# A change to a kernel

A Trainium2 kernel in raw Bass. Each change is traced through the code before it is run; then its result is given, and at the end why.

## The inputs

From the reference program:

~~~python
kernel_name = 'mk_conv_preact_d1_conv_nchw256_r2_33fb9d'
_drawn_inputs = setup_inputs
def setup_inputs(seed: int=0):
    np.random.seed(seed)
    _w = jnp.asarray
    def _rec_inputs():
        import jax
        import jax.numpy as jnp
        _gk = jax.random.key(seed)
        x = -0.0003929 + 0.9999 * jax.random.normal(jax.random.fold_in(_gk, 1), (32, 128, 32, 32), jnp.float32)
        return x
    x = _rec_inputs()
    def _L0_conv_setup():
        import jax, jax.numpy as jnp
        import numpy as np
        KERNEL = 3
        PAD = KERNEL // 2
        def cal_wfft_ortho(weight, n, cout, cin):
            nf = n // 2 + 1
            vfft = jnp.fft.rfft2(weight, s=(n, n), norm='ortho')
            vfft = jnp.transpose(vfft, (2, 3, 0, 1))
            vH = jnp.conj(jnp.swapaxes(vfft, -1, -2))
            wfft = vH @ vfft
            perturb_ratio = 1e-05
            eps = jnp.mean(jnp.diagonal(wfft, axis1=-2, axis2=-1), axis=-1) * perturb_ratio
            m = wfft.shape[-1]
            wfft = wfft + eps[..., None, None] * jnp.eye(m, dtype=wfft.dtype)
            N = vfft.shape[-2]
            I = jnp.eye(N, dtype=wfft.dtype)
            ortho = I - 2.0 * (vfft @ jnp.linalg.solve(wfft, vH))
            ortho = ortho[:, :, :cout, :cin]
            return ortho.reshape(n * nf, cout, cin)
        key = jax.random.key(seed)
        k1, k2, k3 = jax.random.split(key, 3)
        B, C, H = (32, 128, 32)
        x = jax.random.normal(k1, (B, C, H, H), dtype=jnp.float32)
        weight = jax.random.normal(k2, (C, C - 1, KERNEL, KERNEL), dtype=jnp.float32) * 0.05
        bias = jax.random.normal(k3, (C,), dtype=jnp.float32) * 0.01
        return {'x': x, 'weight': weight, 'bias': bias}
    _L0_conv_all = _L0_conv_setup()
    _L0_conv_in = {k: v for k, v in _L0_conv_all.items() if k in ('weight', 'bias')}
    del _L0_conv_all
    return {'x': x, 'L0_conv_weight': _L0_conv_in['weight'], 'L0_conv_bias': _L0_conv_in['bias']}
def setup_inputs(seed=0):
    import zlib
    import numpy as np
    out = dict(_drawn_inputs(seed))
    spreads = {}
    factors = {}
    for name, (base, spread) in spreads.items():
        noise = np.random.default_rng([zlib.crc32(name.encode()), seed]).standard_normal(out[name].shape)
        drawn = base * np.exp(spread * noise) if base else spread * noise
        out[name] = jnp.asarray(drawn.astype(out[name].dtype))
    for name, factor in factors.items():
        out[name] = (out[name] * factor).astype(out[name].dtype)
    return out
~~~

## The kernel

This version passes the check below. Parts that the changes do not touch are left out, as marked.

~~~python
import numpy as np
import concourse.bass as bass
from concourse import mybir
from contextlib import ExitStack
F32 = mybir.dt.float32
I32 = mybir.dt.int32
ALU = mybir.AluOpType
ACT = mybir.ActivationFunctionType
AX = mybir.AxisListType
P = 128
NB, C, CI, H = 32, 128, 127, 32
HW = H * H
N = H + 2
BATCHES, QUADS, G = 5, 29, 4
FB = QUADS * G
NF = BATCHES * 2 * FB
B = 16
NP = C // B
COLS = C + NB
HALF = NB // 2
ROWC = 2 * FB
SP_ = 32
GROUPS = [(s, min(3, QUADS - s)) for s in range(0, QUADS, 3)]
NG = len(GROUPS)
SHIFTS = [(a, b) for a in range(-2, 3) for b in range(-2, 3) if (a, b) != (0, 0)] + [(0, 0)]
ND = len(SHIFTS)
TRI = [sum(C - B * r for r in range(p)) for p in range(NP + 1)]
# ... lines 28 to 31 left out
HC = 3
FT_W = 8 * NK2 + 4 * N + 4 * H + HC * H
CONST_AT, CONST_W = {}, 0
for _name, _w in [("ident", P), ("turn", P), ("avg", P), ("trace", P), ("group", G), ("ngroup", G),
                  ("eblock", B), ("eye", B), ("unit", 2 * B), ("tri", B * B)]:
    CONST_AT[_name] = (CONST_W, _w)
    CONST_W += _w
def frequencies():
    f = [(k1, k2) for k2 in list(range(1, N // 2)) for k1 in range(N)]
    f += [(k1, k2) for k2 in (0, N // 2) for k1 in range(N // 2 + 1)]
    return np.array(f).reshape(BATCHES, G, QUADS, 2).transpose(0, 2, 1, 3)
def fourier_tables():
    t = 2 * np.pi / N
    k2s = np.array(K2S)
    hh, ww, k1 = np.arange(H), np.arange(H), np.arange(N)
# ... lines 47 to 51 left out
    ch, sh = np.cos(t * hh[:, None] * k1[None]), np.sin(t * hh[:, None] * k1[None])
    for j in range(4):
        f1[j, :, j, :, 0], f1[j, :, j, :, 1] = cw, -sw
    for j in range(2):
        f2[j, 0, :, j, 0], f2[j, 0, :, j, 1] = ch, -sh
        f2[j, 1, :, j, 0], f2[j, 1, :, j, 1] = sh, ch
    i1[0, 0, :, 0], i1[0, 1, :, 0] = ch.T, -sh.T
    i1[0, 0, :, 1], i1[0, 1, :, 1] = sh.T, ch.T
# ... lines 60 to 62 left out
    i1[1, 0, :, 0], i1[1, 1, :, 0] = half[:, None] * ch.T, -half[:, None] * sh.T
# ... lines 64 to 74 left out
def tables():
# ... lines 76 to 79 left out
    coef = np.zeros((BATCHES, 8, QUADS, 4, G, 2))
    for n in range(ND):
        coef[:, n % 8, :, n // 8, :, 0] = np.cos(pd[..., n])
        coef[:, n % 8, :, n // 8, :, 1] = -np.sin(pd[..., n])
    coef = np.repeat(coef[:, :, None], B, axis=2).reshape(BATCHES, P, QUADS * 4 * G * 2)
    epsc = np.cos(pd).transpose(2, 0, 1, 3)
    epsc = np.repeat(epsc, NB, axis=0).reshape(P, BATCHES * QUADS * ND)
# ... lines 87 to 89 left out
    c["ident"] = np.eye(P)
# ... lines 91 to 98 left out
    c["eblock"] = (i[:, None] % B == np.arange(B)[None]) & (ri[:, None] == 0)
    c["eye"] = i[:, None] % B == np.arange(B)[None]
    unit = np.zeros((P, 2 * B))
    unit[:, 0] = 1
    c["unit"] = unit
# ... lines 104 to 107 left out
def spread(ap, axis, n):
    a = ap.unsqueeze(axis)
    shape = list(a.shape)
    shape[axis] = n
    return a.to_broadcast(shape)
def build(nc, x, w, bias, fourier, coef, epsc, const, out):
    ctx = ExitStack()
    with ctx:
        arena = ctx.enter_context(nc.sbuf_tensor("arena", [P, 53100], F32))
        psum = [ctx.enter_context(nc.psum_tensor(f"bank{i}", [P, 512], F32)) for i in range(8)]
        shift_mats = nc.dram_tensor("shift_mats", (ND, C, C), F32).ap()
        xhat = nc.dram_tensor("xhat", (BATCHES, NP, P, 2 * QUADS * HALF), F32).ap()
        yhat = nc.dram_tensor("yhat", (2, NFREQ, NB * C), F32).ap()
        class Carve:
            def __init__(self, at):
                self.at = at
            def __call__(self, *shape):
                n = int(np.prod(shape))
# ... lines 126 to 135 left out
        K = {n: consts[:, a:a + wd] for n, (a, wd) in CONST_AT.items()}
        bias_t = keep(1)
        gn_scale, gn_shift = keep(NB), keep(NB)
        eps_all = keep(BATCHES * QUADS)
        terms = keep(4, TRI[NP])
        BASE = keep.at
        unit = K["unit"].rearrange("p (r i) -> p r i", r=2)
# ... lines 143 to 145 left out
        shift_sb = a(ND, C)
        diag = a(ND, C)
        diag_sum, e_d = a(ND), a(ND)
        eps_tab = a(BATCHES * QUADS, ND)
        eps_prod = a(BATCHES * QUADS, ND)
        with ExitStack() as es:
            sem = lambda n: es.enter_context(nc.semaphore(n))
            s_const, s_w, s_tab, s_wt, s_wt_copied, s_a, s_a_copied = map(
                sem, ["s_const", "s_w", "s_tab", "s_wt", "s_wt_copied", "s_a", "s_a_copied"])
            s_chain, s_diag, s_trace, s_shift, s_ad_out, s_terms, s_zero = map(
                sem, ["s_chain", "s_diag", "s_trace", "s_shift", "s_ad_out", "s_terms", "s_zero"])
            per = 4
            nbank = (ND + per - 1) // per
            with nc.Block() as block:
                @block.sync
                def _(sp):
                    sp.dma_start(w_sb, w).then_inc(s_w, 16)
                    sp.dma_start(consts, const).then_inc(s_const, 16)
                    sp.dma_start(bias_t, bias).then_inc(s_const, 16)
                    sp.dma_start(eps_tab, epsc.rearrange("p (a b) -> p a b", b=ND)).then_inc(s_tab, 16)
                    sp.wait_ge(s_shift, 1)
                    sp.dma_start(shift_mats.rearrange("d i j -> i d j"), shift_sb).then_inc(s_ad_out, 16)
                    sp.wait_ge(s_ad_out, 16)
# ... lines 169 to 180 stand in the diff
                @block.tensor
                def _(pe):
                    pe.wait_ge(s_w, 16)
                    pe.wait_ge(s_const, 32)
                    for t in range(9):
                        ins = pe.transpose(psum[t // 4][0:CI, (t % 4) * C:(t % 4) * C + C],
                                           w_sb.rearrange("o (c t) -> o c t", t=9)[:, :, t], K["ident"])
                    ins.then_inc(s_wt, 1)
                    pe.wait_ge(s_wt_copied, 1)
                    for n, (d1, d2) in enumerate(SHIFTS):
                        if n % per == 0 and n // per >= 2:
                            pe.wait_ge(s_a_copied, n // per - 1)
                        pairs = [(a1, a2) for a1 in range(3) for a2 in range(3)
                                 if 0 <= a1 - d1 < 3 and 0 <= a2 - d2 < 3]
                        for m, (a1, a2) in enumerate(pairs):
                            ins = pe.matmul(psum[4 + (n // per) % 2][:, (n % per) * C:(n % per) * C + C],
                                            w_t[0:CI, 3 * a1 + a2, :], w_t[0:CI, 3 * (a1 - d1) + a2 - d2, :],
                                            start=m == 0, stop=m == len(pairs) - 1)
                        if n % per == per - 1 or n == ND - 1:
                            ins.then_inc(s_a, 1)
                    pe.wait_ge(s_diag, 1)
                    pe.matmul(psum[3][:, 0:ND], K["trace"], diag_sum, start=True, stop=True).then_inc(s_trace, 1)
                @block.scalar
                def _(act):
                    act.wait_ge(s_wt, 1)
                    for bank in range(3):
                        n = min(4, 9 - 4 * bank)
                        ins = act.copy(w_t[0:CI, 4 * bank:4 * bank + n, :],
                                       psum[bank][0:CI, 0:n * C].rearrange("p (t c) -> p t c", c=C))
                    ins.then_inc(s_wt_copied, 1)
                    for g in range(nbank):
                        n = min(per, ND - per * g)
                        act.wait_ge(s_a, g + 1)
                        act.copy(shift_sb[:, per * g:per * g + n, :],
                                 psum[4 + g % 2][:, 0:n * C].rearrange("p (t c) -> p t c", c=C)).then_inc(s_a_copied, 1)
                @block.vector
                def _(dve):
                    n = [0]
                    def link(ins):
                        n[0] += 1
                        ins.then_inc(s_chain, 1)
                        dve.wait_ge(s_chain, n[0])
                    ident_d = spread(K["ident"], 1, ND)
                    dve.wait_ge(s_const, 32)
                    dve.wait_ge(s_a_copied, nbank)
                    link(dve.tensor_tensor(diag, shift_sb, ident_d, ALU.mult))
                    dve.tensor_reduce(diag_sum, diag, AX.X, ALU.add).then_inc(s_diag, 1)
                    dve.wait_ge(s_trace, 1)
                    link(dve.tensor_copy(e_d, psum[3][:, 0:ND]))
                    link(dve.tensor_tensor(diag, ident_d, spread(e_d, 2, C), ALU.mult))
                    dve.tensor_tensor(shift_sb, shift_sb, diag, ALU.add).then_inc(s_shift, 1)
                    dve.wait_ge(s_tab, 16)
                    link(dve.tensor_tensor(eps_prod, eps_tab, spread(e_d, 1, BATCHES * QUADS), ALU.mult))
                    dve.tensor_reduce(eps_all, eps_prod, AX.X, ALU.add)
# ... lines 235 to 246 left out
        TA, S1, TB, S2 = [psum[0:2], psum[2:4], psum[4:6], psum[6:8]]
        with ExitStack() as es:
# ... lines 249 to 254 left out
            with nc.Block() as block:
                @block.sync
                def _(sp):
                    for h in range(2):
                        for q in range(4):
                            if h:
                                sp.wait_ge(s_ta, 2 * (4 * q + 4))
                            sp.dma_start(x_half[:, 4 * q:4 * q + 4, :],
                                         x[h * HALF + 4 * q:h * HALF + 4 * q + 4].rearrange("b c n -> c b n")).then_inc(s_x[q], 16)
                        if h == 0:
                            sp.dma_start(tab, fourier).then_inc(s_tab, 16)
                    for h in range(2):
                        sp.wait_ge(s_s2_cp, 3 * (h + 1) * HALF)
                        for p in range(NP):
                            for bt in range(BATCHES):
                                for r in range(2):
                                    src = xs[p * B:p * B + B, r, bt * FB:(bt + 1) * FB, :].rearrange(
                                        "i (g s) b -> i g (s b)", g=G)
                                    dst = xhat[bt, p, :, h * QUADS * HALF:(h + 1) * QUADS * HALF].rearrange(
                                        "(g r i) n -> i g r n", i=B, r=2)[:, :, r, :]
                                    sp.dma_start(dst, src).then_inc(s_stored, 16)
                    sp.wait_ge(s_stored, 16 * NP * BATCHES * 2 * 2)
                @block.scalar
                def _(act):
                    def copy_a(c):
                        if c >= 2:
                            act.wait_ge(s_s1, 3 * (c - 1))
                        for j in range(2):
                            act.wait_ge(s_ta, 2 * c + j + 1)
                            act.copy(x_t[:, c % 2, 4 * j:4 * j + 4, :],
                                     TA[j][:, :].rearrange("p (k c) -> p k c", c=C)).then_inc(s_ta_cp, 1)
                    def copy_1(c):
                        if c >= 2:
                            act.wait_ge(s_tb, 3 * (c - 1))
                        for j in range(3):
# ... lines 290 to 292 left out
                            act.copy(along_w[:, c % 2, :, 12 * j:12 * j + 4 * n],
# ... lines 294 to 303 left out
                def _(pe):
                    def tr_a(c):
                        pe.wait_ge(s_norm, c + 1)
                        for j in range(2):
                            if c:
                                pe.wait_ge(s_ta_cp, 2 * (c - 1) + j + 1)
                            for k in range(4 * j, 4 * j + 4):
                                ins = pe.transpose(TA[j][:, (k % 4) * C:(k % 4) * C + C],
                                                   x_half[:, c % HALF, k * P:k * P + P], K["ident"])
# ... lines 313 to 323 left out
                    def tr_b(c):
                        pe.wait_ge(s_s1_cp, 3 * c + 3)
                        for j in range(3):
# ... lines 327 to 329 left out
                            for i in range(3):
                                kp = 3 * j + i
                                ins = pe.transpose(TB[u % 2][:, i * C:i * C + C],
                                                   along_w[:, c % 2, 4 * kp:4 * kp + 4, :].rearrange("p a b -> p (a b)"), K["ident"])
# ... lines 334 to 344 left out
                    for h in range(2):
# ... lines 346 to 348 left out
                        pe.matmul(psum[6][:, 0:HALF], K["avg"], mv[:, :, 0], start=True, stop=True).then_inc(s_mean, 1)
                        pe.wait_ge(s_sq, h + 1)
                        pe.matmul(psum[7][:, 0:HALF], K["avg"], sq, start=True, stop=True).then_inc(s_vg, 1)
# ... lines 352 to 365 left out
                def _(dve):
                    cnt = [0]
                    def link(ins):
                        cnt[0] += 1
                        ins.then_inc(s_chain, 1)
                        dve.wait_ge(s_chain, cnt[0])
                    def norm(c):
                        dve.tensor_scalar(x_half[:, c % HALF, :], x_half[:, c % HALF, :], gn_scale[:, c:c + 1],
                                          gn_shift[:, c:c + 1], ALU.mult, ALU.add).then_inc(s_norm, 1)
# ... lines 375 to 382 left out
                    def copy_2(c):
                        for j in range(3):
                            u = 3 * c + j
                            dve.wait_ge(s_s2, u + 1)
                            ps = S2[u % 2][:, 0:12 * N].rearrange("p (k r n) -> p r k n", r=2, n=N)
                            m = 6 if j < 2 else 4
                            ins = dve.tensor_copy(
                                xs[:, :, 6 * j * N:(6 * j + m) * N, c % HALF].rearrange("p r (k n) -> p r k n", n=N),
                                ps[:, :, 0:m, :])
                            if j == 2:
                                ins = dve.tensor_copy(
                                    xs[:, :, (NK2 - 2) * N:, c % HALF].rearrange("p r (k n) -> p r k n", k=2),
                                    ps[:, :, m:, 0:N // 2 + 1])
                            ins.then_inc(s_s2_cp, 1)
                    for h in range(2):
# ... lines 398 to 402 left out
                        link(ins)
# ... lines 404 to 408 left out
                        link(dve.tensor_tensor(sq, psum[6][:, 0:HALF], mv[:, :, 0], ALU.subtract))
                        link(dve.tensor_tensor(sq, sq, sq, ALU.mult))
                        dve.tensor_tensor(sq, sq, mv[:, :, 1], ALU.add).then_inc(s_sq, 1)
                        dve.wait_ge(s_vg, h + 1)
                        link(dve.tensor_scalar(var_g, psum[7][:, 0:HALF], 1e-5, None, ALU.add))
                        dve.reciprocal(r0, var_g).then_inc(s_r0, 1)
                        dve.wait_ge(s_r0, h + 1)
                        dve.wait_ge(s_y0, h + 1)
                        link(dve.reciprocal(ry, y0))
                        link(dve.tensor_tensor(ry, ry, r0, ALU.mult))
                        link(dve.tensor_tensor(ry, ry, y0, ALU.add))
                        link(dve.tensor_scalar(gn_scale[:, hs], ry, 0.5, None, ALU.mult))
                        dve.scalar_tensor_tensor(gn_shift[:, hs], psum[6][:, 0:HALF], -1.0, gn_scale[:, hs],
                                                 ALU.mult, ALU.mult).then_inc(s_gn, 1)
                        dve.wait_ge(s_gn, h + 1)
                        if h:
                            dve.wait_ge(s_stored, 16 * NP * BATCHES * 2)
# ... lines 426 to 436 left out
        U = a(QUADS, NP, COLS)
        Uf = U.rearrange("p s q c -> p s (q c)")
        rhs = a(2, QUADS, HALF)
        coef_t = a(QUADS, 32)
        phase = a(2, 4, P)
        bdp = [a(18 * P) for _ in range(2)]
        bdl = a(2, 3, P)
        cd = a(2, 3, P)
        ce = a(32, SP_)
        dt = a(B, SP_)
        R = a(B, 2, B)
        prod = a(2, B * 2 * B)
        E = prod.rearrange("p a (b c) -> p (a b) c", c=32)
        ys = bdl.rearrange("p a b c -> p (a b c)")[:, 0:4 * C].rearrange("p (a r c) -> p a r c", a=2, r=2)
        eps_b = a(QUADS)
# ... lines 452 to 459 stand in the diff
        def k_of(p, g):
            return p * NG + g
        def col_of(p, k):
            lo = B * (p - 1)
            return Uf[:, :, lo:lo + (COLS - B) * k].rearrange("p s (q c) -> p s q c", c=COLS - B)[:, :, :, 0:B]
        def rhs_cols():
            lo = C - B
            return Uf[:, :, lo:lo + (COLS - B) * NP].rearrange("p s (q c) -> p s q c", c=COLS - B)[:, :, :, 0:NB]
        sem_names = ["coef_in", "phase_made", "m_done", "m_copied", "rhs_in", "rhs_set", "zeroed", "ident_set",
                     "turned_l", "turned_p", "turned_r", "bdl_im", "bdl_re", "bdp_im", "bdp_re", "bdr_im", "bdr_re",
                     "part_done", "part_copied", "last_done", "added", "chain", "d0_read", "cd_made", "u_done",
                     "u_copied", "y_done", "y_copied", "eps_set", "y_out0", "y_out1"]
        with ExitStack() as es:
            S = {n: es.enter_context(nc.semaphore(n)) for n in sem_names}
            nums = [v.num for v in S.values()]
            assert max(nums) - min(nums) == len(nums) - 1
            with nc.Fori(0, BATCHES) as bt:
                with nc.Block() as block:
                    @block.sync
                    def _(sp):
                        sp.dma_start(coef_t, coef[bass.ds(bt, 1), :, :].rearrange(
                            "a p (s n) -> p (a s) n", n=32)).then_inc(S["coef_in"], 16)
                        for p in range(NP):
                            if p:
                                sp.wait_ge(S["rhs_set"], p)
                            sp.dma_start(rhs, xhat[bass.ds(bt, 1), p, :, :].rearrange(
                                "a p (h s b) -> p (a h) s b", h=2, s=QUADS)).then_inc(S["rhs_in"], 16)
                        for s in range(QUADS):
                            sp.wait_ge(S["y_copied"], s + 1)
                            for r in range(2):
                                rows = yhat[r].rearrange("(a g s) (b c) -> a g s b c", a=BATCHES, g=G, c=C)
                                sp.dma_start(rows[bass.ds(bt, 1), :, s].rearrange("a g b c -> (a g) b c"),
                                             ys[:, s % 2, r, :]).then_inc(S[f"y_out{s % 2}"], 16)
                        sp.wait_ge(S["y_out0"], 32 * ((QUADS + 1) // 2))
                        sp.wait_ge(S["y_out1"], 32 * (QUADS // 2))
                    @block.gpsimd
                    def _(pool):
                        def phases(m):
                            for s in range(QUADS):
                                k = m * QUADS + s
                                if k >= 2:
                                    pool.wait_ge(S["m_done"], k - 1)
                                pool.tensor_tensor(phase[:, k % 2, :, :].rearrange("p a (b c) -> p (a b) c", c=B),
                                                   spread(coef_t[:, s, :], 2, B), spread(K["eye"], 1, 32),
                                                   ALU.mult).then_inc(S["phase_made"], 1)
# ... lines 505 to 518 stand in the diff
                        set_rhs(1)
                        phases(1)
                        for p in range(1, NP):
                            for g, (s, n) in enumerate(GROUPS):
                                j = k_of(p - 1, g)
                                pool.wait_ge(S["u_copied"], j + 1)
                                if j >= 2:
                                    pool.wait_ge(S["last_done"], j - 1)
                                v = bdl[:, j % 2, 0:n, :].rearrange("p s (g r m) -> p s g r m", g=G, r=2)
                                pool.tensor_tensor(v[:, :, :, 0, :], spread(U[:, s:s + n, p - 1, 0:B], 2, G),
                                                   spread(spread(K["ngroup"], 1, n), 3, B), ALU.mult).then_inc(S["bdl_re"], 1)
                            pool.wait_ge(S["added"], p * NG)
                            set_ident(p)
                            if p == 1:
                                phases(2)
                            if p + 1 == NP:
                                continue
                            set_rhs(p + 1)
                            k = p
                            for g, (s, n) in enumerate(GROUPS):
# ... lines 539 to 542 left out
                                for t in range(n):
                                    ins = pool.tensor_tensor(
                                        v[:, t, :, :, 0, :], spread(col_of(p + 1, k)[:, s + t], 2, G),
                                        spread(spread(K["ngroup"], 1, k), 3, B), ALU.mult)
                                ins.then_inc(S["bdp_re"], 1)
                        for s in range(QUADS):
                            if s % 3 == 0:
                                pool.wait_ge(S["u_copied"], k_of(NP - 1, s // 3) + 1)
# ... lines 551 to 554 left out
                            v = bdp[s % 2][:, 0:NP * 2 * P].rearrange("p (q r g m) -> p q r g m", q=NP, r=2, g=G)
                            pool.tensor_tensor(v[:, :, 0, :, :], spread(rhs_cols()[:, s], 2, G),
                                               spread(spread(K["group"], 1, NP), 3, NB), ALU.mult).then_inc(S["bdr_re"], 1)
                    @block.tensor
                    def _(pe):
                        def form(m):
                            lo, hi = TRI[M_PASSES[m][0]], TRI[M_PASSES[m][1]]
                            for s in range(QUADS):
                                k = m * QUADS + s
# ... lines 564 to 566 left out
                                for ch in range(4):
                                    ins = pe.matmul(psum[6 + k % 2][:, 0:hi - lo], phase[:, k % 2, ch, :],
                                                    terms[:, ch, lo:hi], start=ch == 0, stop=ch == 3)
                                ins.then_inc(S["m_done"], 1)
                        def apply(p, g):
# ... lines 572 to 574 left out
                            if k >= 2:
                                pe.wait_ge(S["u_copied"], k - 1)
                            for t in range(n):
                                ins = pe.matmul(psum[k % 2][:, t * COLS:(t + 1) * COLS], cd[:, k % 2, t, :],
                                                U[:, s + t, p, :], start=True, stop=True)
                            ins.then_inc(S["u_done"], 1)
                        def turn_last(p, g):
                            s, n = GROUPS[g]
                            j = k_of(p - 1, g)
                            pe.wait_ge(S["u_copied"], j + 1)
                            if j >= 1:
                                pe.wait_ge(S["bdl_im"], j)
                            pe.matmul(psum[4][:, 0:n * B], K["turn"], U[:, s:s + n, p - 1, 0:B],
                                      start=True, stop=True).then_inc(S["turned_l"], 1)
                        def last(p, g):
# ... lines 590 to 595 left out
                            for t in range(n):
                                ins = pe.matmul(psum[2 + j % 2][:, t * COLS:(t + 1) * COLS], bdl[:, j % 2, t, :],
                                                U[:, s + t, p - 1, :], start=True, stop=True)
                            ins.then_inc(S["last_done"], 1)
                        def turn_part(p, g):
# ... lines 601 to 604 left out
                            pe.matmul(psum[5][:, 0:n * (p - 1) * B], K["turn"], col_of(p, p - 1)[:, s:s + n],
                                      start=True, stop=True).then_inc(S["turned_p"], 1)
                        def part(p, g):
                            s, n = GROUPS[g]
                            j = k_of(p - 2, g)
                            pe.wait_ge(S["bdp_im"], j + 1)
                            pe.wait_ge(S["bdp_re"], j + 1)
                            bank = psum[6 + (NM + j) % 2]
                            if j >= 2:
                                pe.wait_ge(S["part_copied"], j - 1)
                            else:
                                pe.wait_ge(S["m_copied"], NM - 1 + j)
                            w_ = COLS - B
                            for t in range(n):
                                for q in range(p - 2, -1, -1):
                                    skip = B * (p - q - 1)
# ... lines 621 to 630 stand in the diff
                        for p in range(NP):
                            if p == 0:
                                pe.wait_ge(S["rhs_set"], 1)
                            if p == 1:
                                pe.wait_ge(S["zeroed"], 1)
                            pe.wait_ge(S["ident_set"], p + 1)
                            for i in range(NG + 3):
                                if i < NG:
                                    apply(p, i)
                                if p + 1 < NP and 0 <= i - 2 < NG:
                                    turn_last(p + 1, i - 2)
                                if p + 1 < NP and 0 <= i - 3 < NG:
                                    last(p + 1, i - 3)
                            if p + 1 == NP:
                                break
                            if p == 0:
                                form(2)
                            if p + 2 < NP:
# ... lines 649 to 656 left out
                        def turn_rhs(s):
                            pe.wait_ge(S["u_copied"], k_of(NP - 1, s // 3) + 1)
                            if s >= 2:
                                pe.wait_ge(S["bdr_im"], s - 1)
                            else:
                                pe.wait_ge(S["bdl_im"], (NP - 1) * NG)
                                pe.wait_ge(S["bdp_im"], NJP)
                            pe.matmul(psum[4 + s % 2][:, 0:NP * NB], K["turn"], rhs_cols()[:, s],
                                      start=True, stop=True).then_inc(S["turned_r"], 1)
                        pe.wait_ge(S["part_copied"], NJP)
                        turn_rhs(0)
                        for s in range(QUADS):
                            if s + 1 < QUADS:
                                turn_rhs(s + 1)
                            pe.wait_ge(S["bdr_im"], s + 1)
                            pe.wait_ge(S["bdr_re"], s + 1)
                            if s >= 2:
                                pe.wait_ge(S["y_copied"], s - 1)
                            v = bdp[s % 2][:, 0:NP * 2 * P].rearrange("p (q r m) -> p q r m", q=NP, r=2)
# ... lines 676 to 682 stand in the diff
                        def rows(m):
                            r0, r1 = M_PASSES[m]
                            for s in range(QUADS):
                                k = m * QUADS + s
# ... lines 687 to 696 stand in the diff
                        for p in range(NP):
# ... lines 698 to 705 stand in the diff
                                continue
                            def im_part(g):
                                s, n = GROUPS[g]
                                j = k_of(p, g)
                                act.wait_ge(S["turned_p"], j + 1)
                                if j >= 2:
                                    act.wait_ge(S["part_done"], j - 1)
                                k = p + 1
                                v = bdp[j % 2][:, 0:n * k * P].rearrange("p (s g r m) -> p s g r m", s=n * k, g=G, r=2)
                                for g_ in range(G):
                                    ins = act.activation(v[:, :, g_, 1, :], psum[5][:, 0:n * k * B].rearrange(
                                        "p (s m) -> p s m", m=B), ACT.Copy, scale=K["group"][:, g_:g_ + 1])
                                ins.then_inc(S["bdp_im"], 1)
                            im_part(0)
                            for g, (s, n) in enumerate(GROUPS):
                                if g + 1 < NG:
                                    im_part(g + 1)
                                j = k_of(p, g)
# ... lines 724 to 731 stand in the diff
                            if s >= 2:
                                act.wait_ge(S[f"y_out{s % 2}"], 32 * (s // 2))
                            act.activation(ys[:, s % 2, :, :].rearrange("p a b -> p (a b)"), psum[6 + s % 2][:, 0:2 * C],
                                           ACT.Copy, scale=eps_b[:, s:s + 1]).then_inc(S["y_copied"], 1)
                    @block.vector
                    def _(dve):
                        cnt = [0]
                        def link(ins):
# ... lines 740 to 762 stand in the diff
                            for _ in range(3):
                                link(dve.reciprocal(inv_root, root))
                                link(dve.tensor_tensor(inv_root, inv_root, half_rd, ALU.mult))
                                link(dve.scalar_tensor_tensor(root, root, 0.5, inv_root, ALU.mult, ALU.add))
                            link(dve.tensor_tensor(scale_tri, K["tri"].rearrange("p (k m) -> p k m", k=B), spread(root, 1, B), ALU.mult))
                            Ev = E.rearrange("p (r m) (t i) -> p r i m t", r=2, t=2)
                            for ro, ti, h, sign in ((0, 0, 0, 1.0), (1, 0, 1, 1.0), (0, 1, 1, -1.0), (1, 1, 0, 1.0)):
                                ins = dve.scalar_tensor_tensor(Ev[:, ro, :, :, ti], R[:, :, h, :], sign, scale_tri, ALU.mult, ALU.mult)
                            link(ins)
                            link(dve.transpose(ce.rearrange("p a b -> p (a b)"), E.rearrange("p a b -> p (a b)")))
                        def c_diag(p, g):
                            s, n = GROUPS[g]
                            k = k_of(p, g)
                            if k >= 2:
                                dve.wait_ge(S["u_done"], k - 1)
                            dve.tensor_tensor(
                                cd[:, k % 2, 0:n, :].rearrange("p s (g m) -> p s g m", g=G),
                                spread(ce[:, :, s:s + n].rearrange("p m s -> p s m"), 2, G),
                                spread(spread(K["group"], 1, n), 3, 32), ALU.mult).then_inc(S["cd_made"], 1)
                        def im_last(p, g):
                            s, n = GROUPS[g]
                            j = k_of(p - 1, g)
                            dve.wait_ge(S["turned_l"], j + 1)
                            if j >= 2:
                                dve.wait_ge(S["last_done"], j - 1)
                            v = bdl[:, j % 2, 0:n, :].rearrange("p s (g r m) -> p s g r m", g=G, r=2)
                            dve.tensor_tensor(v[:, :, :, 1, :],
                                              spread(psum[4][:, 0:n * B].rearrange("p (s m) -> p s m", m=B), 2, G),
                                              spread(spread(K["group"], 1, n), 3, B), ALU.mult).then_inc(S["bdl_im"], 1)
                        def add(p, g):
                            s, n = GROUPS[g]
                            j = k_of(p - 1, g)
# ... lines 795 to 807 stand in the diff
                            if p == 0:
                                dve.wait_ge(S["rhs_set"], 2)
                                dve.wait_ge(S["zeroed"], 1)
                                dve.wait_ge(S["m_copied"], 2 * QUADS)
                            elif p + 1 < NP:
                                dve.wait_ge(S["part_copied"], p * NG)
                            for i in range(NG + 4):
                                if i < NG:
                                    c_diag(p, i)
                                if p + 1 < NP and 0 <= i - 2 < NG:
                                    im_last(p + 1, i - 2)
                                if p + 1 < NP and 0 <= i - 4 < NG:
                                    add(p + 1, i - 4)
                            if p + 1 < NP:
                                dve.wait_ge(S["added"], (p + 1) * NG)
                                factor()
                        for s in range(QUADS):
# ... lines 825 to 829 left out
                            v = bdp[s % 2][:, 0:NP * 2 * P].rearrange("p (q r g m) -> p q r g m", q=NP, r=2, g=G)
                            dve.tensor_tensor(v[:, :, 1, :, :],
                                              spread(psum[4 + s % 2][:, 0:NP * NB].rearrange("p (q m) -> p q m", m=NB), 2, G),
                                              spread(spread(K["group"], 1, NP), 3, NB), ALU.mult).then_inc(S["bdr_im"], 1)
# ... lines 834 to 846 left out
        S1, TB, S2 = psum[0:2], psum[2:4], psum[4:8]
        CW = HC * NK2 * 2
        UNITS = [(0, 4), (4, 8), (8, NHC)]
        with ExitStack() as es:
# ... lines 851 to 858 left out
            with nc.Block() as block:
                @block.sync
                def _(sp):
                    sp.wait_ge(s_zero, 1)
                    for q in range(NB // BQ):
                        if q >= 2:
                            sp.wait_ge(s_s1, 3 * (q - 1) * BQ)
                        cols = slice(q * BQ * C, (q + 1) * BQ * C)
                        for r in range(2):
                            sp.dma_start(y_t[r * N:(r + 1) * N, q % 2, 0:NK2 - 2, :],
                                         yhat[r, 0:inner, cols].rearrange("(k n) c -> n k c", n=N)).then_inc(s_yl[q % 2], 16)
                            sp.dma_start(y_t[r * N:r * N + N // 2 + 1, q % 2, NK2 - 2:, :],
                                         yhat[r, inner:, cols].rearrange("(k n) c -> n k c", k=2)).then_inc(s_yl[q % 2], 16)
                        if q == 0:
                            sp.dma_start(tab, fourier).then_inc(s_tab, 16)
                        for b in range(BQ * q, BQ * q + BQ):
                            if b >= 4:
                                sp.wait_ge(s_lin, b - 3)
                            sp.dma_start(x_in[:, b % 4, :], x[b]).then_inc(s_xin[b % 4], 16)
                @block.scalar
                def _(act):
                    def copy_1(b):
                        if b >= 2:
                            act.wait_ge(s_tb, 3 * (b - 1))
                        for j in range(3):
                            u = 3 * b + j
                            act.wait_ge(s_s1, u + 1)
                            act.copy(along_h[:, b % 2, :, 12 * j:12 * j + 12],
# ... lines 887 to 896 left out
                def _(pe):
                    pe.wait_ge(s_tab, 16)
                    for it in range(NB + 2):
# ... lines 900 to 915 left out
                        if 0 <= b < NB:
                            pe.wait_ge(s_s1_cp, 3 * b + 3)
                            flat = along_h[:, b % 2, :, :].rearrange("p a b -> p (a b)")
                            for j, (c0, c1) in enumerate(UNITS):
# ... lines 920 to 922 left out
                                for k in range(c0, c1):
                                    n = min(CW, 2 * NK2 * H - k * CW)
                                    ins = pe.transpose(TB[u % 2][0:n, (k - c0) * C:(k - c0 + 1) * C],
                                                       flat[:, k * CW:k * CW + n], K["ident"])
# ... lines 927 to 941 left out
                def _(dve):
                    dve.memset(y_t[0:2 * N, :, NK2 - 2:, :], 0.0).then_inc(s_zero, 1)
                    dve.tensor_scalar(gs1, gn_scale, -1.0, 1.0, ALU.mult, ALU.add)
                    dve.tensor_scalar(gs2, gn_shift, -1.0, bias_t, ALU.mult, ALU.add).then_inc(s_aff, 1)
                    for it in range(1, NB + 2):
# ... lines 947 to 961 left out
                        if b >= 0:
                            dve.wait_ge(s_lin, b + 1)
                            for j, (c0, c1) in enumerate(UNITS):
                                u = 3 * b + j
                                dve.wait_ge(s_s2, u + 1)
                                lo, hi = c0 * HC * H, min(HW, c1 * HC * H)
                                ins = dve.tensor_tensor(res[:, b % 4, lo:hi], S2[u % 4][:, 0:hi - lo],
                                                        res[:, b % 4, lo:hi], ALU.add)
# ... lines 970 to 995 left out
~~~

## The check

Each version is built for the chip and then run in the instruction-level simulator with its race detector on. The run must end, and the outputs must be finite and agree with the reference within bounds. A version can fail by a data race, a semaphore race, a deadlock, NaN or inf, wrong values, a read of memory that it has not written, or a refusal by the build. The simulator fills memory that was never written with NaN and refuses most reads of bytes that still belong to an earlier tile. The race detector takes semaphore waits and drains, with what follows from them, as order. Queue order serves between TensorE's matmuls and transposes, except in the row-tile case below; on another engine it does not order a compute instruction's write after an earlier compute instruction's read, whatever the distance. It also counts as data races, when nothing orders them, two engines on one PSUM bank and 32-partition quadrant, reads included; two matmuls from different row tiles of one tiling mode into one bank and quadrant; and two Pool instructions in which different Q7 cores both read or both write the same 16 partitions, the cores being counted from each operand's start partition. A wait on an engine's compute instruction covers its earlier compute instructions. Most reads of SBUF or PSUM bytes last written under another tensor's name are refused, padding included.

## Change 1, to the kernel above

~~~diff
--- before.py
+++ after.py
@@ -169,12 +169,11 @@
                     sp.wait_ge(s_zero, 1)
                     for p in range(NP):
                         for ch in range(3):
-                            for slot in range(8):
-                                sp.dma_start(terms[slot * B:slot * B + B, ch, TRI[p]:TRI[p + 1]],
-                                             shift_mats[ch * 8 + slot, B * p:B * p + B, B * p:]).then_inc(s_terms, 16)
+                            sp.dma_start(terms[:, ch, TRI[p]:TRI[p + 1]],
+                                         shift_mats[ch * 8:ch * 8 + 8, B * p:B * p + B, B * p:]).then_inc(s_terms, 16)
                         sp.dma_start(terms[0:B, 3, TRI[p]:TRI[p + 1]],
                                      shift_mats[24, B * p:B * p + B, B * p:]).then_inc(s_terms, 16)
-                    sp.wait_ge(s_terms, 16 * NP * ND)
+                    sp.wait_ge(s_terms, 16 * NP * 4)
                 @block.gpsimd
                 def _(pool):
                     pool.memset(terms[:, 3, :], 0.0).then_inc(s_zero, 1)
@@ -452,8 +451,9 @@
         rd, root, inv_root, half_rd = a(B), a(B), a(B), a(B)
         q3 = a(3, B)
         scale_tri = a(B, B)
+        col = a(2, B)
         print("floats used", a.at)
-        D_AT = COLS - B
+        IW = COLS - B
         M_PASSES = [(0, 1), (1, 4), (4, 8)]
         NM = QUADS * len(M_PASSES)
         NJP = (NP - 2) * NG
@@ -505,14 +505,14 @@
                         def set_rhs(p):
                             pool.wait_ge(S["rhs_in"], 16 * (p + 1))
                             for hh in range(2):
-                                lo = C - B * (p + 1) + hh * HALF
+                                lo = C - B * p + hh * HALF
                                 ins = pool.tensor_copy(U[:, :, p, lo:lo + HALF], rhs[:, hh, :, :])
                             ins.then_inc(S["rhs_set"], 1)
                         def set_ident(p):
-                            pool.tensor_copy(U[:, :, p, D_AT:], spread(K["eblock"], 1, QUADS)).then_inc(S["ident_set"], 1)
+                            pool.tensor_copy(U[:, :, p, 0:B], spread(K["eblock"], 1, QUADS)).then_inc(S["ident_set"], 1)
                         pool.wait_ge(S["coef_in"], 16)
                         phases(0)
-                        pool.memset(U[:, :, 1:, C:D_AT], 0.0).then_inc(S["zeroed"], 1)
+                        pool.memset(U[:, :, 1:, IW:], 0.0).then_inc(S["zeroed"], 1)
                         pool.wait_ge(S["d0_read"], 1)
                         set_ident(0)
                         set_rhs(0)
@@ -621,10 +621,8 @@
                                     pe.matmul(bank[:, t * w_:t * w_ + COLS - skip],
                                               bdp[j % 2][:, (t * (p - 1) + q) * P:(t * (p - 1) + q + 1) * P],
                                               U[:, s + t, q, skip:], start=q == p - 2, stop=False)
-                                pe.matmul(bank[:, t * w_:t * w_ + B], K["ident"], U[:, s + t, p, D_AT:],
-                                          start=False, stop=False)
-                                ins = pe.matmul(bank[:, t * w_ + B:t * w_ + COLS - B * p], K["ident"],
-                                                U[:, s + t, p, 0:D_AT - B * p], start=False, stop=True)
+                                ins = pe.matmul(bank[:, t * w_:t * w_ + COLS - B * p], K["ident"],
+                                                U[:, s + t, p, 0:COLS - B * p], start=False, stop=True)
                             ins.then_inc(S["part_done"], 1)
                         form(0)
                         form(1)
@@ -676,7 +674,7 @@
                             for r in range(2):
                                 for q in range(NP - 1, -1, -1):
                                     ins = pe.matmul(psum[6 + s % 2][:, r * C:r * C + B * (q + 1)], v[:, q, r, :],
-                                                    U[:, s, q, D_AT - B * q:], start=q == NP - 1, stop=q == 0)
+                                                    U[:, s, q, IW - B * q:], start=q == NP - 1, stop=q == 0)
                             ins.then_inc(S["y_done"], 1)
                     @block.scalar
                     def _(act):
@@ -687,10 +685,7 @@
                                 act.wait_ge(S["m_done"], k + 1)
                                 for p in range(r0, r1):
                                     lo = TRI[p] - TRI[r0]
-                                    ins = act.copy(U[:, s, p, D_AT:], psum[6 + k % 2][:, lo:lo + B])
-                                    if p < NP - 1:
-                                        ins = act.copy(U[:, s, p, 0:C - B * (p + 1)],
-                                                       psum[6 + k % 2][:, lo + B:lo + C - B * p])
+                                    ins = act.copy(U[:, s, p, 0:C - B * p], psum[6 + k % 2][:, lo:lo + C - B * p])
                                 ins.then_inc(S["m_copied"], 1)
                         rows(0)
                         rows(1)
@@ -698,8 +693,9 @@
                             for g, (s, n) in enumerate(GROUPS):
                                 k = k_of(p, g)
                                 act.wait_ge(S["u_done"], k + 1)
-                                act.copy(U[:, s:s + n, p, :], psum[k % 2][:, 0:n * COLS].rearrange(
-                                    "p (s c) -> p s c", c=COLS)).then_inc(S["u_copied"], 1)
+                                ps = psum[k % 2][:, 0:n * COLS].rearrange("p (s c) -> p s c", c=COLS)
+                                act.copy(U[:, s:s + n, p, 0:IW], ps[:, :, B:])
+                                act.copy(U[:, s:s + n, p, IW:], ps[:, :, 0:B]).then_inc(S["u_copied"], 1)
                             if p == 0:
                                 rows(2)
                             if p + 2 >= NP:
@@ -724,8 +720,7 @@
                                 act.wait_ge(S["part_done"], j + 1)
                                 w_ = COLS - B
                                 ps = psum[6 + (NM + j) % 2][:, 0:n * w_].rearrange("p (s c) -> p s c", c=w_)
-                                act.copy(U[:, s:s + n, p + 2, D_AT:], ps[:, :, 0:B])
-                                act.copy(U[:, s:s + n, p + 2, 0:C], ps[:, :, B:w_]).then_inc(S["part_copied"], 1)
+                                act.copy(U[:, s:s + n, p + 2, 0:w_], ps).then_inc(S["part_copied"], 1)
                         act.wait_ge(S["eps_set"], 1)
                         for s in range(QUADS):
                             act.wait_ge(S["y_done"], s + 1)
@@ -740,23 +735,40 @@
                             cnt[0] += 1
                             ins.then_inc(S["chain"], 1)
                             dve.wait_ge(S["chain"], cnt[0])
+                        def mark(ins):
+                            cnt[0] += 1
+                            ins.then_inc(S["chain"], 1)
+                            return cnt[0]
+                        def await_(count):
+                            dve.wait_ge(S["chain"], count)
                         def factor():
                             link(dve.transpose(R.rearrange("p a b c -> p (a b c)"), dt.rearrange("p a b -> p (a b)")))
+                            link(dve.tensor_copy(col, R[:, 0, :, :]))
                             for j in range(B):
                                 n = B - 1 - j
-                                link(dve.reciprocal(rd[:, j:j + 1], R[:, j, 0, j:j + 1]))
-                                if n:
-                                    dve.tensor_scalar(q3[:, 1:3, 0:n], R[:, j, :, j + 1:], rd[:, j:j + 1], -1.0, ALU.mult, ALU.mult)
-                                    link(dve.tensor_scalar(q3[:, 0, 0:n], R[:, j, 1, j + 1:], rd[:, j:j + 1], None, ALU.mult))
-                                link(dve.tensor_copy(R[:, j, :, j:], unit[:, :, 0:B - j]))
-                                if n:
-                                    pr = [prod[:, h, 0:B * 2 * n].rearrange("p (k r i) -> p k r i", k=B, r=2) for h in range(2)]
-                                    for h in range(2):
-                                        ins = dve.tensor_tensor(pr[h], spread(spread(R[:, :, h, j], 2, 2), 3, n),
-                                                                spread(q3[:, 1 - h:3 - h, 0:n], 1, B), ALU.mult)
-                                    link(ins)
-                                    link(dve.tensor_tensor(R[:, :, :, j + 1:], R[:, :, :, j + 1:], pr[0], ALU.add))
-                                    link(dve.tensor_tensor(R[:, :, :, j + 1:], R[:, :, :, j + 1:], pr[1], ALU.add))
+                                c_rd = mark(dve.reciprocal(rd[:, j:j + 1], col[:, 0, j:j + 1]))
+                                if n == 0:
+                                    await_(c_add)
+                                    c_unit = mark(dve.tensor_copy(R[:, j, :, j:], unit[:, :, 0:B - j]))
+                                    await_(c_unit)
+                                    continue
+                                await_(c_rd)
+                                dve.tensor_scalar(q3[:, 1:3, 0:n], col[:, :, j + 1:], rd[:, j:j + 1], -1.0, ALU.mult, ALU.mult)
+                                dve.tensor_scalar(q3[:, 0, 0:n], col[:, 1, j + 1:], rd[:, j:j + 1], None, ALU.mult)
+                                c_unit = mark(dve.tensor_copy(R[:, j, :, j:], unit[:, :, 0:B - j]))
+                                await_(c_unit)
+                                pr = [prod[:, h, 0:B * 2 * n].rearrange("p (k r i) -> p k r i", k=B, r=2) for h in range(2)]
+                                c_pr = [mark(dve.tensor_tensor(pr[h], spread(spread(R[:, :, h, j], 2, 2), 3, n),
+                                                               spread(q3[:, 1 - h:3 - h, 0:n], 1, B), ALU.mult))
+                                        for h in range(2)]
+                                await_(c_pr[0])
+                                c_col = mark(dve.tensor_tensor(col[:, :, j + 1:], R[:, j + 1, :, j + 1:], pr[0][:, j + 1], ALU.add))
+                                await_(c_col)
+                                c_add = mark(dve.tensor_tensor(R[:, :, :, j + 1:], R[:, :, :, j + 1:], pr[0], ALU.add))
+                                c_col = mark(dve.tensor_tensor(col[:, :, j + 1:], col[:, :, j + 1:], pr[1][:, j + 1], ALU.add))
+                                await_(c_add)
+                                c_add = mark(dve.tensor_tensor(R[:, :, :, j + 1:], R[:, :, :, j + 1:], pr[1], ALU.add))
+                                await_(c_col)
                             dve.tensor_scalar(half_rd, rd, 0.5, None, ALU.mult)
                             link(dve.tensor_scalar(root.bitcast(I32), rd.bitcast(I32), 1, None, ALU.arith_shift_right))
                             link(dve.tensor_scalar(root.bitcast(I32), root.bitcast(I32), float(0x1FBD1DF5), None, ALU.add))
@@ -795,13 +807,13 @@
                             dve.wait_ge(S["last_done"], j + 1)
                             ps = psum[2 + j % 2][:, 0:n * COLS].rearrange("p (s c) -> p s c", c=COLS)
                             dve.tensor_tensor(dt[:, :, s:s + n], ps[:, :, 0:B].rearrange("p s c -> p c s"),
-                                              U[:, s:s + n, p, D_AT:].rearrange("p s c -> p c s"), ALU.add)
-                            dve.tensor_tensor(U[:, s:s + n, p, 0:D_AT], ps[:, :, B:], U[:, s:s + n, p, 0:D_AT],
+                                              U[:, s:s + n, p, 0:B].rearrange("p s c -> p c s"), ALU.add)
+                            dve.tensor_tensor(U[:, s:s + n, p, B:], ps[:, :, B:], U[:, s:s + n, p, B:],
                                               ALU.add).then_inc(S["added"], 1)
                         dve.tensor_copy(eps_b, eps_all[:, bass.ds(bt * QUADS, QUADS)]).then_inc(S["eps_set"], 1)
                         dve.tensor_copy(dt[:, :, QUADS:], spread(K["eblock"], 2, SP_ - QUADS))
                         dve.wait_ge(S["m_copied"], QUADS)
-                        dve.tensor_copy(dt[:, :, 0:QUADS], U[:, :, 0, D_AT:].rearrange("p s c -> p c s")).then_inc(S["d0_read"], 1)
+                        dve.tensor_copy(dt[:, :, 0:QUADS], U[:, :, 0, 0:B].rearrange("p s c -> p c s")).then_inc(S["d0_read"], 1)
                         dve.wait_ge(S["d0_read"], 1)
                         factor()
                         for p in range(NP):
~~~

### Trace

1. Hunks in diff order.
- Block 1 sync: 8 slot DMAs per `ch` become one, `terms[:, ch, ...]` from `shift_mats[ch*8:ch*8+8, ...]`. The `s_terms` target becomes `16 * NP * 4`.
- New `col = a(2, B)`; `D_AT` is renamed `IW` (144).
- `set_rhs`, `set_ident` and the memset move inside each `U` row.
- `part` merges two identity matmuls; the y matmul uses `IW`.
- ACT `rows`, the apply copy and the part copy change columns.
- `factor` is rewritten around `col`, `mark` and `await_`.
- `add` and the first `dt` copy read the diagonal at 0:16.

2. Terms DMA. The destination is [128, w] and the source is [8, 16, w], with w = 128 - 16p, so the element counts agree. Is the rank mismatch legal? The passing `sp.dma_start(rows..."(a g) b c", ys[:, s % 2, r, :])` pairs [4, 32, 128] with [128, 128], so equal counts in order are accepted there despite the rank mismatch. Partition `slot*16 + row` matches source order. Partitions come from dim 0 of the SBUF side. Each p issues 3 + 1 DMAs, 8*4 = 32 in all, and 32*16 = 512 equals the new wait. The `s_ad_out` and `s_zero` waits still precede them.

3. Space. CONST_W is 840; bias and gn add 65; `eps_all` 145; `terms` 4*576 = 2304; together 3354 floats.
The solve stage: U 37120, rhs 928, coef_t 928, phase 1024, bdp 4608, bdl 768, cd 768, ce 1024, dt 512, R 512, prod 1024, eps_b 29, four B vectors 64, q3 48, scale_tri 256, col 32, giving 49645.
The total is 52999 floats (211996 bytes) against 53100 (212400 bytes). It fits by 101 floats. Carve's body is left out; the printed shapes leave room.

4. Layout of row p before apply. `rows` writes 0:128-16p (diagonal block first), and `set_rhs` writes 128-16p to 160-16p.
- Row 0: blocks 0:128, rhs 128:160. It is full, and the memset starts at row 1.
- Row 1: blocks 0:112, rhs 112:144, zeros 144:160. Full.
- Row 2: blocks 0:96, rhs 96:128, and 128:144 not yet written. Is that gap read? `part(2)` reads only `0:COLS - B*p` = 0:128. Its q=0 matmul reads `U[0, 16:]`, 144 columns with start=True, so every bank column is written. ACT then writes `0:w_` = 0:144. With zeros at 144:160 the row is whole.
- Row 7: `part` reads 0:48, and the copy again fills 0:144. The gap question closes for every row.

5. Alignment through elimination. `apply(0)` multiplies [ident, blocks 1..7, rhs]. ACT stores `ps[B:]` at 0:144 and `ps[0:B]` at 144:160, giving blocks 0:112, rhs 112:144, inverse 144:160. `last(1)` sends those columns to PSUM. `add` takes `ps[0:16]` + U[1, 0:16] as block 1's diagonal, and `ps[16:160]` + U[1, 16:160] lines up blocks 2..7 at 16:112, rhs at 112:144, and inverse against zeros.
After apply(1): blocks 2..7 at 0:96, rhs 96:128, fill 128:144, inverse 144:160. Row 2 from `part` has blocks 0:96, rhs 96:128, fill 128:144, so it agrees.
`col_of` reads 16(p-1-q) in row q and `rhs_cols` reads 112-16q. Both match post-apply positions. The y matmul reads `144-16q:`, which is 16(q+1) wide.

6. PSUM. The merged identity matmul writes `t*144` to `t*144+160-16p`, inside columns opened by q=p-2. The last t ends at 432, below 512. A later t's start clears bits only after earlier columns are finished. Splitting the ACT copy adds a read of the same bank before the increment, and the increment sits on the second copy, whose wait covers the first.

7. Orders around moved columns.
Could `set_ident(p)` overwrite 0:16 before `add` reads it? Pool waits `added` >= p*NG, and `added` sits on the instruction after the `dt` read. For row 0 it waits `d0_read`, itself behind `m_copied` = 29, so ACT's write is ordered too.
PE's apply is behind `ident_set`, which is behind `added`, hence sees DVE's B: write. Pool's memset at 144:160 is ordered by `zeroed` to both DVE (p=0) and PE (p=1). ACT rewrites those columns only after `u_done`. Against `rows(1)` (at most 0:112) and `set_rhs(1)` (112:144) it is disjoint. `set_rhs(2)` writes 96:128 while `rows(2)` touches rows 4..7 only.
For DVE's read of row p+1, `part_copied` >= p*NG covers the ACT loop that filled it.

8. `factor`, j=0. `col` is linked, then `reciprocal` reads col[0,0] and `await_(c_rd)` follows. The two q3 writes read col. `c_unit` writes R[0], whose earlier read into col is complete. `await_(c_unit)` covers both q3 writes. The two products read R column 0 and q3.
After `await_(c_pr[0])`, c_col reads R[1,:,1:] and pr[0][1] and writes col[1:]. `await_(c_col)` also covers pr[1], issued earlier, and c_col's read of R before c_add overwrites it. The second col add reads finished col and pr[1]. `await_(c_add)` precedes the second R add. `await_(c_col)` leaves that R add outstanding.

9. Is the outstanding R add a race? The next j issues `reciprocal` from `col` into rd, neither of which the add touches. `await_(c_rd)` follows a later instruction on the same strict FIFO engine, so it covers the add before q3, R or prod is touched. j=7 has n=8 and repeats this. At j=14, n=1: pr[0][:, 15] is in range and col[:, :, 15:] is one wide. At j=15, `await_(c_add)` orders the unit copy after the final R add, and `await_(c_unit)` covers rd[15] for `half_rd`.

10. Values and semaphore. col's sum is (R[j+1] + pr0) + pr1, the same order as R's own, so pivots are unchanged. Taking q3 from col while R[j] becomes unit is the same data. `chain` is incremented only by DVE, once per `mark` or `link` through one shared `cnt`; waits at older counts are met by in-order increments from one engine. Operands start at partition 0 and stay fp32, so no quadrant clash arises.

11. Weighing. The riskiest access is the final `R[:, :, :, j + 1:]` add left in flight, closed by `await_(c_rd)` in the next trip and `await_(c_add)` in the last. Second is the unwritten 128:144 of row 2, closed by the 144-column part copy. Remaining doubt lies in left-out lines and the DMA shape pairing. The forecast is a pass.

Verdict before the run: it passes the check (chance of passing: 91 in 100).

### Result

The version passed the check.

## Why change 1 passed

A near version failed with a data race:

~~~text
RaceCondition: Single-core race (core 0)
WRITE(arena) without proper synchronization with prior op WRITE(arena) which is DVE instruction #534, but this WRITE is only synchronized with DVE instructions through #533.
Prior Instruction I-8827 : DVE TensorTensor wait:S[chain]>=120 out=[dt.float32@arena_set+51049:[[53100, 128], [16, 32]]] in=[dt.float32@arena_set+51049:[[53100, 128], [16, 32]], dt.float32@arena_set+52058:[[53100, 128], [1, 32]]] op=AluOpType.add  update:S[chain]++1
Current Instruction I-8830 : DVE TensorCopy out=[dt.float32@arena_set+51529:[[53100, 128], [16, 2]]] in=[dt.float32@arena_set+552:[[53100, 128], [16, 2]]]  update:S[chain]++1
~~~

From that version to this one:

~~~diff
--- before.py
+++ after.py
@@ -749,4 +749,5 @@
                                 c_rd = mark(dve.reciprocal(rd[:, j:j + 1], col[:, 0, j:j + 1]))
                                 if n == 0:
+                                    await_(c_add)
                                     c_unit = mark(dve.tensor_copy(R[:, j, :, j:], unit[:, :, 0:B - j]))
                                     await_(c_unit)
~~~

The easiest place to break is the last `R` add of each trip of `factor`. The trip ends with `await_(c_col)`, which leaves that add outstanding.

Recounting `chain` for the first `factor()`: two links, then eight increments per trip for j = 0 to 13, reach 114. In trip j=14 the first `R` add is 120, the second `col` add 121 and the last `R` add 122. The near version's message matches: its prior TensorTensor carries `wait:S[chain]>=120`. The DVE then waited only for 121, so the order ended at #533 and #534 stayed open.

`R` starts at float 51034. The prior output from 51049 is therefore `R[:, :, :, 15:]`, and the current output at 51529, 480 floats further, is `R[:, 15, :, 15:]`. The prior writes 32 floats per partition and the current two, and those two are among the 32. In trips with `n > 0`, `await_(c_rd)` follows a later DVE instruction and covers the add. The `n == 0` branch skips that wait, and its `await_(c_add)`, at 122, takes its place before the unit copy.

The deciding rule comes from the check, and the message bears it out: a semaphore wait or a drain, not DVE queue order, orders two writes, and a wait on an engine's compute instruction covers its earlier compute instructions. The Trainium skill measures same-engine read-after-write hazards on DVE but gives no write-after-write case, so the near version's effect on a chip is not known from it.

The trace in hindsight. The forecast was right. Step 9 decided it: it asked whether the outstanding add races and named `await_(c_rd)` for the middle trips and `await_(c_add)` at j=15, exactly the line whose absence failed in the near version. Step 3's layout agrees with the message's addresses: `R` at 51034, the second half of `prod` at 52058. Its total of 52999 floats stands on recount. Two points rested on inference: `Carve`'s omitted body in step 3, and in step 2 the pairing of the [8, 16, w] source with a [128, w] destination. The pass settles that the build and simulator accept both.

To carry over. When a same-engine chain is loosened so that a loop trip ends with an instruction outstanding, check the next trip and every special branch, such as a last trip with `n == 0`, for a wait that covers that instruction before its bytes are touched again.
